# A change to a kernel

A Trainium2 kernel in raw Bass. Each change is traced through the code before it is run; then its result is given, and at the end why.

## The inputs

The reference program's inputs, by name, type and shape:

~~~text
x: float32 [2, 1024, 256]
ctx_1024: float32 [2, 77, 256]
mask_BxS2_bk0: bool [2, 77]
g_xattn: float32 [1]
g_ffn: float32 [1]
L0_xattn_W: float32 [256, 256]
L0_xattn_b: float32 [256]
L0_ffn_w_router: float32 [256, 8]
L0_ffn_fc1_w: float32 [8, 256, 512]
L0_ffn_fc2_w: float32 [8, 256, 256]
L0_ffn_gate_w: float32 [256, 512]
L0_ffn_up_w: float32 [256, 512]
L0_ffn_down_w: float32 [512, 256]
~~~

## The kernel

This version passes the check below. Parts that the changes do not touch are left out, as marked.

~~~python
import concourse.bass as bass
from concourse import mybir
from contextlib import ExitStack
F32 = mybir.dt.float32
F32R = mybir.dt.float32r
BF16 = mybir.dt.bfloat16
I32 = mybir.dt.int32
U8 = mybir.dt.uint8
ALU = mybir.AluOpType
ACT = mybir.ActivationFunctionType
X = mybir.AxisListType.X
P = 128
B, S, D = 2, 1024, 256
J = 77
# ... lines 15 to 17 left out
NT = TOK // P
TB = S // P
NG = 8
GT = NT // NG
GN = GT * P
K = D // P
# ... lines 24 to 30 left out
ROW = D + 4
# ... lines 32 to 34 left out
EPS = 1e-5
SCH = 6
WCH = 3 * E
CHUNKS = SCH + WCH
SLOTS = 4
LOADS = 8
SMALL = 2 + K + K * E
NH = 2
HT = NT // NH
# ... lines 44 to 52 stand in the diff
    parts = nc.dram_tensor("parts", [2 * TOK, D], F32).ap()
    x_v = x.rearrange("b (p t) d -> b p t d", t=TB)
    out_v = out.rearrange("b (p t) d -> b p t d", t=TB)
    parts_v = parts.rearrange("(k b p t) d -> k b p t d", k=2, b=B, t=TB)
    with ExitStack() as ctx:
        here = [16640]
        def at_byte(name, shape, dt, byte):
            return nc.alloc_sbuf_tensor_at(name, shape, dt, offset=byte)
        def sb(name, shape, dt=F32):
# ... lines 62 to 65 left out
            h = at_byte(name, shape, dt, here[0])
            here[0] += (n + 31) // 32 * 32
            return h
        def sem(name):
            return ctx.enter_context(nc.semaphore(name))
        ew_hi_at = here[0]
        ew_hi = sb("ew_hi", [P, WCH, 512], F32R)
        ew_lo_at = here[0]
        ew_lo = sb("ew_lo", [P, WCH, 512], F32R)
        sw_at = here[0]
        sw_hi = sb("sw_hi", [P, SCH, 512], F32R)
        sw_lo = sb("sw_lo", [P, SCH, 512], F32R)
        acc = sb("acc", [P, NT, D])
        hrows_at = here[0]
        hrows = sb("hrows", [P, NT, ROW])
        ht_hi_at = here[0]
        ht_hi = sb("ht_hi", [P, K, TOK], F32R)
# ... lines 83 to 103 stand in the diff
        lgx = at_byte("lgx", [P, HT, 2 * E], F32, a3)
        lg = at_byte("lg", [P, HT, E], F32, a3 + 512)
        qa = at_byte("qa", [P, HT, E], F32, a3 + 768)
        oh = at_byte("oh", [P, 2, HT, E], F32, a3 + 1024)
        place = at_byte("place", [P, HT, E], F32, a3 + 1536)
        q = at_byte("q", [P, 2, HT, E], F32, a3 + 1792)
        cmp9 = at_byte("cmp9", [P, N_TILES, E + 1], F32, a3 + 4096)
        cmp9b = at_byte("cmp9b", [P, N_TILES, E + 1], F32, a3 + 4096 + 1408)
        m_xt_hi = at_byte("m_xt_hi", [P, 2, D], F32R, ht_hi_at)
        m_xt_lo = at_byte("m_xt_lo", [P, 2, D], F32R, ht_hi_at + 2048)
        y_out = at_byte("y_out", [P, SLOTS, D], F32, ht_hi_at + 8192)
        low_buf = at_byte("low_buf", [P, NT, D], F32, ew_hi_at)
        high_buf = at_byte("high_buf", [P, NT, D], F32, ew_hi_at + 16384)
        ident = sb("ident", [P, P])
        ones = sb("ones", [P, P], BF16)
        before = sb("before", [P, P], BF16)
# ... lines 120 to 125 left out
        half = sb("half", [P, GT * 2])
        st1 = sb("st1", [P, NT, 6])
        mv1 = sb("mv1", [P, NT, 2])
        nm1 = sb("nm1", [P, NT])
        ve1 = sb("ve1", [P, NT])
        rs1 = sb("rs1", [P, NT])
# ... lines 132 to 139 left out
        s_inv = sb("s_inv", [P, NT])
# ... lines 141 to 165 left out
        w_t = sb("w_t", [P, N_TILES])
        pad_rows = sb("pad_rows", [P, ROW])
        assert here[0] <= 229376, here[0]
        bank = [ctx.enter_context(nc.psum_tensor(f"bank{i}", [P, 512], F32)) for i in range(8)]
        GU = ((bank[0], bank[1]), (bank[2], bank[3]))
# ... lines 171 to 180 stand in the diff
        x_in = [sem(f"x_in{g}") for g in range(NG)]
        small_in, wt_in, yT_in, y_in, mask_in = (sem(n) for n in ("small_in", "wt_in", "yT_in", "y_in", "mask_in"))
        chunk_in = [sem(f"chunk_in{i}") for i in range(CHUNKS // 2)]
        tile_in = [sem(f"tile_in{i}") for i in range(LOADS)]
        part_out = [sem(f"part_out{i}") for i in range(SLOTS)]
        low_in = [sem(f"low_in{g}") for g in range(NS)]
        high_in = [sem(f"high_in{g}") for g in range(NS)]
        def after(eng, name, value):
            if not (isinstance(value, int) and value <= 0):
                eng.wait_ge(s[name], value)
# ... lines 191 to 196 left out
        def batch_of(g):
            return g // (NG // B)
        def chunk_bufs(i):
            c = ORDER[i]
            raw_, hi_, lo_ = (sw_raw, sw_hi, sw_lo) if c < SCH else (ew_raw, ew_hi, ew_lo)
            c = c if c < SCH else c - SCH
            return raw_[:, c, :], hi_[:, c, :], lo_[:, c, :]
        def by_pool(i):
            return i < IN_A or i in MID
# ... lines 206 to 213 stand in the diff
        block = ctx.enter_context(nc.Block())
        @block.sync
        def _(sp):
            def load_x(g):
                b, t = g // (NG // B), GT * (g % (NG // B))
                sp.dma_start(acc[:, GT * g:GT * g + GT, :], x_v[b, :, t:t + GT, :]).then_inc(x_in[g], 16)
# ... lines 220 to 226 left out
            for i in range(0, CHUNKS, 2):
                c = ORDER[i]
                to = sw_raw[:, c:c + 2, :] if c < SCH else ew_raw[:, c - SCH:c - SCH + 2, :]
                sp.dma_start(to, chunks[c:c + 2].rearrange("c p n -> p c n")).then_inc(chunk_in[i // 2], 16)
            after(sp, "const_r", 6)
# ... lines 232 to 254 left out
            for g in range(NS - 1):
                after(sp, "done", g + 1)
                b, t = g // (NS // B), ST * (g % (NS // B))
                sp.dma_start(out_v[b, :, t:t + ST, :], acc[:, ST * g:ST * g + ST, :]).then_inc(s["outs"], 16)
            after(sp, "dn_added", TOK // P)
            sp.dma_start(out_v[B - 1, :, TB - 2:TB, :], acc[:, NT - 2:NT, :]).then_inc(s["outs"], 16)
# ... lines 261 to 264 left out
        def _(pool):
            pool.memset(ident[:], 0.0).then_inc(s["const_i"], 1)
            pool.memset(half[:], -0.5).then_inc(s["const_m"], 1)
            pool.wait_ge(s["const_i"], 1)
            pool.affine_select(out=ident[:], in_=ident[:], compare_op=ALU.not_equal, fill=1.0, base=0,
                               pattern=[[-1, P]], channel_multiplier=1).then_inc(s["const_i"], 1)
            pool.wait_ge(s["const_m"], 1)
            pre = {"1": 0, "2": 0}
            def rstd(which, sl, ve, mv, nm, rs):
                n = sl.stop - sl.start
                pool.tensor_scalar(ve[:, sl], mv[:, sl, 1], EPS, None, ALU.add).then_inc(s["pre" + which], 1)
                pool.tensor_scalar(nm[:, sl], mv[:, sl, 0], -1.0, None, ALU.mult).then_inc(s["pre" + which], 1)
                pre[which] += 2
                pool.wait_ge(s["pre" + which], pre[which])
                return pool.tensor_tensor(out=rs[:, sl], in0=ve[:, sl], in1=half[:, 0:n], op=ALU.pow)
            def rstd_first(g0, g1):
                pool.wait_ge(s["mean1"], g1)
                rstd("1", slice(GT * g0, GT * g1), ve1, mv1, nm1, rs1).then_inc(s["rstd1"], g1 - g0)
            def norm_first(g):
                after(pool, "rstd1", g + 1)
                after(pool, "xt_ps", g - 1)
                for j in range(GT):
                    i = GT * g + j
                    pool.tensor_scalar(xn[g % 2][:, j, :], acc[:, i, :], nm1[:, i:i + 1], rs1[:, i:i + 1],
                                       ALU.add, ALU.mult).then_inc(s["xn_ready"], 1)
            def rstd_second(g):
                pool.wait_ge(s["mean2"], g + 1)
                sl = slice(GT * g, GT * g + GT)
# ... lines 293 to 300 stand in the diff
            pool.wait_ge(s["const_c"], 1)
            pool.affine_select(out=before[:], in_=ones[:], compare_op=ALU.is_gt, fill=0.0, base=0,
                               pattern=[[1, P]], channel_multiplier=-1).then_inc(s["const_c"], 1)
            for t_, step_, n_, base_, by_row in ((e_m8, 1, E, -E, 0), (e_reg, REGION, E, 0, 0),
                                                 (tix, 1, N_TILES, 0, 0), (e9, 1, E + 1, 0, 0),
                                                 (down3, -1, SLOTS, SLOTS - 1, 0)):
                pool.iota(t_[:], pattern=[[step_, n_]], base=base_, channel_multiplier=by_row,
                          allow_small_or_imprecise_dtypes=True).then_inc(s["const_c"], 1)
            pool.iota(hrows[:, :, D].rearrange("p (b t) -> p b t", b=B), pattern=[[S, B], [1, TB]], base=0,
                      channel_multiplier=TB, allow_small_or_imprecise_dtypes=True).then_inc(s["const_r"], 1)
            pool.memset(pad_rows[:, 0:D], 0.0).then_inc(s["const_r"], 1)
            pool.memset(pad_rows[:, D:D + 1], NOWHERE).then_inc(s["const_r"], 1)
            pool.memset(pad_rows[:, D + 1:ROW], 0.0).then_inc(s["const_r"], 3)
            def weight_fields(h):
                sl = slice(HT * h, HT * h + HT)
                after(pool, "tg_half", 2)
                after(pool, "w_tanh", h + 1)
                pool.tensor_scalar(hrows[:, sl, D + 2], wsm[:, 3, sl], tgh[:, 0:1], tgh[:, 0:1], ALU.mult, ALU.add)\
                    .then_inc(s["fields"], 1)
                pool.tensor_scalar(hrows[:, sl, D + 3], wsm[:, 3, sl], tgh[:, 1:2], None, ALU.mult)\
                    .then_inc(s["fields"], 1)
            def scatter(h, n0, n1):
                if n0 == 0:
                    after(pool, "h_ready", HT * (h + 1))
                    after(pool, "fields", 2 * (h + 1))
                    after(pool, "low_expert", h + 1)
                    after(pool, "const_r", 6)
                    after(pool, "slots", h + 1)
                for n in range(n0, n1):
                    k, i = n % 2, n // 2
                    pool.indirect_dma_start(
                        out=rows, out_offset=bass.IndirectOffsetOnAxis(ap=slot[:, h, k, i:i + 1], axis=0),
                        in_=hrows[:, HT * h + i, :], in_offset=None, bounds_check=PAD_ROW - 1, oob_is_err=False,
# ... lines 334 to 363 stand in the diff
                pool.indirect_dma_start(
                    out=parts, out_offset=bass.IndirectOffsetOnAxis(ap=dst[:, t:t + 1], axis=0),
                    in_=y_out[:, t % SLOTS, :], in_offset=None, bounds_check=2 * TOK - 1, oob_is_err=False,
                ).then_inc(part_out[t % SLOTS], 16)
        @block.scalar
# ... lines 369 to 380 stand in the diff
                hi(chunk_bufs(i)[1], chunk_bufs(i)[0], "chunk_h")
# ... lines 382 to 387 stand in the diff
                    a.activation(yp[:, o, :], bank[7][:, o * B * J:(o + 1) * B * J], ACT.Relu, bias=bcol[:, o:o + 1])\
                        .then_inc(s["yp_r"], 1)
# ... lines 390 to 396 stand in the diff
                    after(a, "xp_ps", K * g + o + 1)
                    a.activation(xp[g % 2][:, o, :], BP[o][:, 0:GN], ACT.Relu, bias=bcol[:, o:o + 1])\
                        .then_inc(s["xp"], 1)
            def softmax_exp(g):
                after(a, "sc_max", g + 1)
                for j in range(GT):
                    i = GT * g + j
                    a.activation(s_in[g % 2][:, j, :], s_in[g % 2][:, j, :], ACT.Exp, bias=s_max[:, i:i + 1],
                                 accum_out=s_sum[:, i:i + 1]).then_inc(s["sc_exp"], 1)
# ... lines 406 to 412 stand in the diff
                    i = GT * g + j
                    a.activation(hrows[:, i, 0:D], acc[:, i, :], ACT.Identity, bias=nb2[:, i:i + 1],
                                 scale=rs2[:, i:i + 1]).then_inc(s["h_ready"], 1)
            def turn_h(g):
                after(a, "hT_ps", g + 1)
                hi(ht_hi[:, :, g * GN:(g + 1) * GN], bank[5][:].rearrange("p (k n) -> p k n", k=K), "ht_h")
            def silu(n):
                after(a, "gate_ps", n + 1)
                after(a, "act_l", n - 1)
                a.activation(act[:, n % 2, :], GU[n % 2][0][:], ACT.Silu).then_inc(s["sil"], 1)
            def silu_hi(n):
                after(a, "prod", n + 1)
                after(a, "dn_ps", n - 1)
                hi(act_hi[:, n % 2, :], act[:, n % 2, :], "act_h")
            def weight_tanh(h):
                sl = slice(HT * h, HT * h + HT)
# ... lines 429 to 438 stand in the diff
                    softmax_exp(t - 1)
# ... lines 440 to 445 stand in the diff
                    cut_hi(i)
                done += chunks_at(t)
            norm_second(NG - 3)
            turn_h(NG - 3)
            weight_tanh(0)
# ... lines 451 to 454 left out
            silu(1)
            silu_hi(0)
            turn_h(NG - 2)
            silu_hi(1)
            norm_second(NG - 1)
# ... lines 460 to 471 stand in the diff
                silu_hi(n)
            def m_x(t, p):
                after(a, "xT_ps", t + 1)
                after(a, "h1_ps", t - 1)
                hi(m_xt_hi[:, p, :], M_X[:, 0:D], "xT_h")
# ... lines 477 to 480 left out
            def m_a(t, p):
                after(a, "aT_ps", t + 1)
                after(a, "y2_ps", t - 1)
                hi(act_hi[:, p, 0:I], M_A[:, 0:I], "aT_h")
            def m_y(t, p):
# ... lines 486 to 489 left out
                a.activation(y_out[:, t % SLOTS, :], M_Y[p][:, 0:D], ACT.Identity, scale=w_t[:, t:t + 1])\
# ... lines 491 to 518 left out
            a.dma_start(out_v[B - 1, :, TB - ST:TB - 2, :], acc[:, NT - ST:NT - 2, :]).then_inc(s["outs"], 16)
        @block.vector
        def _(v):
            TT, TS, STT = v.tensor_tensor, v.tensor_scalar, v.scalar_tensor_tensor
            def lo(out_, in_, hi_, name):
                return TT(out_, in_, hi_.bitcast(F32), ALU.subtract).then_inc(s[name], 1)
            def stats_first(g):
                v.wait_ge(x_in[g], 16)
                for j in range(GT):
                    v.bn_stats(st1[:, GT * g + j, :], acc[:, GT * g + j, :]).then_inc(s["stats1"], 1)
                v.wait_ge(s["stats1"], GT * g + GT)
                for j in range(GT):
                    ins = v.bn_aggr(mv1[:, GT * g + j, :], st1[:, GT * g + j, :])
                ins.then_inc(s["mean1"], 1)
            def softmax_in(g):
                after(v, "sc_ps", g + 1)
                after(v, "eT_ps", g - 1)
                TT(s_in[g % 2][:], bank[2][:, 0:GT * J].rearrange("p (t j) -> p t j", t=GT),
                   bc_mid(mbias[:, batch_of(g), :], GT), ALU.add).then_inc(s["sc_in"], 1)
                after(v, "sc_in", g + 1)
                v.tensor_reduce(s_max[:, GT * g:GT * g + GT], s_in[g % 2][:], X, ALU.max, negate=True)\
                    .then_inc(s["sc_max"], 1)
            def softmax_out(g):
                sl = slice(GT * g, GT * g + GT)
                after(v, "sc_exp", GT * (g + 1))
                v.reciprocal(s_inv[:, sl], s_sum[:, sl]).then_inc(s["s_inv"], 1)
                after(v, "s_inv", g + 1)
                TS(s_coef[:, sl], s_inv[:, sl], tg[:, 0:1], None, ALU.mult).then_inc(s["coef"], 1)
            def residual(g):
                after(v, "mt_ps", g + 1)
                after(v, "coef", g + 1)
                for j in range(GT):
                    i = GT * g + j
                    STT(out=acc[:, i, :], in0=bank[4][:, j * D:j * D + D], scalar=s_coef[:, i:i + 1], in1=acc[:, i, :],
                        op0=ALU.mult, op1=ALU.add).then_inc(s["resid"], 1)
            def stats_second(g):
                for j in range(GT):
                    after(v, "resid", GT * g + j + 1)
                    v.bn_stats(st2[:, GT * g + j, :], acc[:, GT * g + j, :]).then_inc(s["stats2"], 1)
                after(v, "stats2", GT * g + GT)
# ... lines 559 to 564 stand in the diff
                lo(ht_lo[:, :, sl], bank[5][:].rearrange("p (k n) -> p k n", k=K), ht_hi[:, :, sl], "ht_l")
            def product(n):
                after(v, "sil", n + 1)
                after(v, "up_ps", n + 1)
                TT(act[:, n % 2, :], act[:, n % 2, :], GU[n % 2][1][:], ALU.mult).then_inc(s["prod"], 1)
            def product_lo(n):
                after(v, "act_h", n + 1)
                after(v, "dn_ps", n - 1)
                lo(act_lo[:, n % 2, :], act[:, n % 2, :], act_hi[:, n % 2, :], "act_l")
            def add_down(g):
                after(v, "dn_ps", FC * g + FC if g < NS - 1 else 0)
                for j in range(ST):
                    i = ST * g + j
                    if g == NS - 1:
                        after(v, "last_ps", j // 2 + 1)
# ... lines 580 to 586 stand in the diff
            lo(wr[:, :, E:2 * E], wr_raw, wr[:, :, 0:E], "wr_l")
            after(v, "tanh_g", 1)
            TS(tgh[:, 0:1], tg[:, 1:2], 0.5, None, ALU.mult).then_inc(s["tg_half"], 1)
            TS(tgh[:, 1:2], tg[:, 1:2], -1.0 / TOK, None, ALU.mult).then_inc(s["tg_half"], 1)
            n = {"rt": 0, "tb": 0}
# ... lines 592 to 595 left out
            def read_logits(h):
                after(v, "lg_ps", (NG // NH) * (h + 1))
                lp = bank[6][:, HT * h * 2 * E:HT * (h + 1) * 2 * E].rearrange("p (t e) -> p t e", e=2 * E)
                v.tensor_copy(lgx[:], lp).then_inc(s["lg_read"], 1)
            def top(h, k):
                sl = slice(HT * h, HT * h + HT)
                then(v.tensor_reduce(mx[:, k, sl], lg[:], X, ALU.max))
                then(TT(qa[:], lg[:], bc_last(mx[:, k, sl], E), ALU.is_equal))
                then(TT(qa[:], qa[:], bc_mid(e_m8[:], HT), ALU.mult))
                then(v.tensor_reduce(idx[:, k, sl], qa[:], X, ALU.min))
                then(TT(oh[:, k], bc_mid(e_m8[:], HT), bc_last(idx[:, k, sl], E), ALU.is_equal))
# ... lines 607 to 610 left out
            def second_choice(h):
                sl = slice(HT * h, HT * h + HT)
                then(STT(out=lg[:], in0=oh[:, 0], scalar=-BIG, in1=lg[:], op0=ALU.mult, op1=ALU.add))
                top(h, 1)
                TT(pick[:, sl, :], oh[:, 0], oh[:, 1], ALU.add).then_inc(s["picked"], 1)
            def weigh(h):
                sl = slice(HT * h, HT * h + HT)
                after(v, "picked", h + 1)
                TT(wsm[:, 0, sl], idx[:, 0, sl], idx[:, 1, sl], ALU.is_lt).then_inc(s["wts"], 1)
                TT(wsm[:, 1, sl], mx[:, 0, sl], mx[:, 1, sl], ALU.subtract).then_inc(s["wts"], 1)
                TT(hrows[:, sl, D + 1], idx[:, 0, sl], idx[:, 1, sl], ALU.min).then_inc(s["low_expert"], 1)
                after(v, "wts", 3 * h + 2)
                STT(out=wsm[:, 2, sl], in0=wsm[:, 0, sl], scalar=-0.5, in1=wsm[:, 1, sl], op0=ALU.add, op1=ALU.mult)\
                    .then_inc(s["wts"], 1)
            def slots(h, ps):
                after(v, "rank_ps", h + 1)
                rk = ps[:, 0:HT * E].rearrange("p (t e) -> p t e", e=E)
                TT(place[:], rk, bc_mid(e_reg[:], HT), ALU.add).then_inc(s["placed"], 1)
                after(v, "placed", h + 1)
                then(TT(q[:].rearrange("p k t e -> p k (t e)"), oh[:].rearrange("p k t e -> p k (t e)"),
                        bc_mid(place[:].rearrange("p t e -> p (t e)"), 2), ALU.mult))
# ... lines 632 to 667 stand in the diff
            weigh(0)
            softmax_in(NG - 1)
            slots(0, bank[7])
            residual(NG - 2)
# ... lines 672 to 677 stand in the diff
            product_lo(0)
            product(1)
            turn_h(NG - 2)
            product_lo(1)
            product(2)
            turn_h(NG - 1)
# ... lines 684 to 693 left out
            slots(1, bank[5])
            v.tensor_copy(cnt[:], bank[5][:, HT * E:(HT + 1) * E]).then_inc(s["tb"], 1)
# ... lines 696 to 711 left out
            for k in range(2):
                TS(turns_f[:, k, :], down3[:], cum[:, 3, E - 2 + k:E - 1 + k], None, ALU.add).then_inc(s["tb"], 1)
# ... lines 714 to 718 left out
            TS(turns_n[:], turns_i[:], 2, 4, ALU.arith_shift_right, ALU.logical_shift_left).then_inc(s["tiles_known"], 1)
            then(TT(cmp9[:, :, 0:E], bc_mid(cum[:, 3, :], N_TILES), bc_last(tix[:], E), ALU.is_le), "tb")
            then(v.tensor_reduce(t_exp[:], cmp9[:, :, 0:E], X, ALU.add), "tb")
            TS(t_w[:], t_exp[:], float(E - 1), None, ALU.min).then_inc(s["tiles_known"], 1)
            TS(t_expm[:], t_exp[:], -float(E), None, ALU.add).then_inc(s["t_expm"], 1)
# ... lines 724 to 745 left out
            def m_dst(t):
# ... lines 747 to 749 left out
                TS(dst_tmp[:, t:t + 1], hrows[:, i, D + 1:D + 2], t_expm[:, t:t + 1], float(TOK),
                   ALU.not_equal, ALU.mult).then_inc(s["dst_t"], 1)
                after(v, "dst_t", t + 1)
                TT(dst[:, t:t + 1], dst_tmp[:, t:t + 1], hrows[:, i, D:D + 1], ALU.add).then_inc(s["dst_f"], 1)
                STT(out=w_t[:, t:t + 1], in0=dst_tmp[:, t:t + 1], scalar=hrows[:, i, D + 3:D + 4],
                    in1=hrows[:, i, D + 2:D + 3], op0=ALU.mult, op1=ALU.add).then_inc(s["w_f"], 1)
            def m_prod(t, p):
                after(v, "m_sil", t + 1)
                TT(act[:, p, 0:I], act[:, p, 0:I], M_H[p][:, I:2 * I], ALU.mult).then_inc(s["m_prod"], 1)
# ... lines 759 to 781 left out
            def add_low(g):
# ... lines 783 to 785 left out
                TT(acc[:, sl, :], acc[:, sl, :], low_buf[:, sl, :], ALU.add).then_inc(s["low_added"], 1)
            def add_high(g):
# ... lines 788 to 790 left out
                TT(acc[:, sl, :], acc[:, sl, :], high_buf[:, sl, :], ALU.add).then_inc(s["done"], 1)
# ... lines 792 to 805 left out
            after(v, "done", NS)
            add_down(NS - 1)
        @block.tensor
        def _(pe):
            both = lambda h, l, *ix: (h[ix], l[ix])
            full_ = slice(None)
            def mm3(ps, lhs, rhs, n, first=True, last=True, lone=True):
                i, total, ins = 0, 3 * n, None
                for k in range(n):
                    (lh, ll), (rh, rl) = lhs(k), rhs(k)
                    for a, b in ((lh, rh), (lh, rl), (ll, rh)):
                        ins = pe.matmul(ps, a, b, start=first and i == 0, stop=last and i == total - 1,
# ... lines 818 to 849 stand in the diff
                b = batch_of(g)
                for j in range(GT):
                    for k in range(K):
                        ins = pe.matmul(bank[2][:, j * J:(j + 1) * J], xp[g % 2][:, k, j * P:j * P + P],
                                        yp[:, k, b * J:(b + 1) * J], start=k == 0, stop=k == K - 1)
# ... lines 855 to 871 stand in the diff
                after(pe, "ht_l", g)
                for k in range(K):
                    for j in range(GT):
                        ins = pe.transpose(bank[5][:, k * GN + j * P:k * GN + j * P + P],
                                           hrows[:, GT * g + j, k * P:(k + 1) * P], ident[:])
                ins.then_inc(s["hT_ps"], 1)
            def router(g):
                after(pe, "ht_l", g + 1)
                for j in range(GT):
                    i = GT * g + j
                    at_ = i * 2 * E
                    for k in range(K):
                        pe.matmul(bank[6][:, at_:at_ + 2 * E], ht_hi[:, k, i * P:(i + 1) * P], wr[:, k, :],
                                  start=k == 0, stop=False, skip_group_check=True)
                        ins = pe.matmul(bank[6][:, at_:at_ + E], ht_lo[:, k, i * P:(i + 1) * P], wr[:, k, 0:E],
                                        start=False, stop=k == K - 1, skip_group_check=True)
                ins.then_inc(s["lg_ps"], 1)
            def rank_in_tile(h, ps):
                here_ = HT * h
                pe.matmul(ps[:, 0:HT * E], before[:], pick[:, here_:here_ + HT, :].rearrange("p t e -> p (t e)"),
                          start=True, stop=False, skip_group_check=True)
            def rank_past(h, ps, j):
                t0, t1 = max(0, j + 1 - HT * h), HT + 1 if h == NH - 1 else HT
                return pe.matmul(ps[:, t0 * E:t1 * E].rearrange("p (t e) -> p t e", e=E), ones[:],
                                 bc_mid(pick[:, j, :], t1 - t0), start=False, stop=t1 == t0 + 1, skip_group_check=True)
            def rank_first(ps):
                after(pe, "picked", 1)
                rank_in_tile(0, ps)
                for j in range(HT - 1):
                    ins = rank_past(0, ps, j)
                ins.then_inc(s["rank_ps"], 1)
            def gate_up(n):
                g, f = n // FC, n % FC
                after(pe, "ht_l", (SN // GN) * (g + 1))
                after(pe, "chunk_lp", 4)
                after(pe, "prod", n - 1)
                for ps, c, name in ((GU[n % 2][0], 0, "gate_ps"), (GU[n % 2][1], 2, "up_ps")):
                    if n == 0 and c == 2:
# ... lines 910 to 916 stand in the diff
            def gate_up_down(n, m):
                g, f = n // FC, n % FC
                e, b = m // FC, m % FC
                after(pe, "ht_l", (SN // GN) * (g + 1))
                after(pe, "prod", n - 1)
                fs, gs = slice(f * P, f * P + P), slice(g * SN, (g + 1) * SN)
# ... lines 923 to 926 left out
                for i, (k, x_, y_) in enumerate(rest):
                    ins = pe.matmul(gate[:], x_[:, k, fs], y_[:, k, gs], start=i == 0, stop=i == len(rest) - 1,
                                    skip_group_check=True)
                    if i == len(rest) - 1:
                        ins.then_inc(s["gate_ps"], 1)
                    if n == 5:
                        if i == 0:
                            rank_in_tile(1, bank[5])
                        for j in range(3 * i, min(3 * i + 3, NT)):
                            ins = rank_past(1, bank[5], j)
# ... lines 937 to 940 left out
                for i, (k, x_, y_) in enumerate(rest):
                    ins = pe.matmul(up[:], x_[:, 2 + k, fs], y_[:, k, gs], start=i == 0, stop=i == len(rest) - 1,
                                    skip_group_check=True)
                    if i == len(rest) - 1:
                        ins.then_inc(s["up_ps"], 1)
                    for j2 in (2 * i, 2 * i + 1):
                        j, way = j2 // 3, j2 % 3
                        a_, w_ = ((act_hi, sw_hi), (act_hi, sw_lo), (act_lo, sw_hi))[way]
                        ins = pe.matmul(BD[e][j // 2][:, (j % 2) * D:(j % 2) * D + D], a_[:, m % 2, j * P:j * P + P],
                                        w_[:, 4 + b // 2, (b % 2) * D:(b % 2) * D + D],
                                        start=b == 0 and j % 2 == 0 and way == 0, stop=b == FC - 1 and way == 2,
                                        skip_group_check=True)
                ins.then_inc(s["dn_ps"], 1)
            def down_may_write(g, f):
                if f == 0 and g == 1:
                    after(pe, "tb", 1)
                elif f == 0:
                    after(pe, "dn_added", ST * (g - 1))
            def down(n):
                g, f = n // FC, n % FC
                after(pe, "chunk_lp", SCH)
                after(pe, "act_l", n + 1)
                down_may_write(g, f)
                for j in range(ST):
                    ins = mm3(BD[g][j // 2][:, (j % 2) * D:(j % 2) * D + D],
                              lambda k: both(act_hi, act_lo, full_, n % 2, slice(j * P, j * P + P)),
                              lambda k: both(sw_hi, sw_lo, full_, 4 + f // 2, slice((f % 2) * D, (f % 2) * D + D)),
                              1, first=f == 0 and j % 2 == 0, last=f == FC - 1, lone=False)
                    if n == UNITS - 1 and j % 2 == 1:
# ... lines 970 to 979 stand in the diff
                    scores(t - 1)
                if t == 0:
                    after(pe, "yp_r", K)
# ... lines 983 to 992 stand in the diff
                    matched(t - 1)
            scores(NG - 1)
            turn_h(NG - 3)
            after(pe, "xp", K * NG)
# ... lines 997 to 999 left out
            turn_e(NG - 1)
            after(pe, "sc_in", NG)
            gate_up(1)
            router(NG - 3)
            turn_h(NG - 2)
            gate_up(2)
            router(NG - 2)
            turn_h(NG - 1)
            after(pe, "resid", NT)
# ... lines 1009 to 1036 left out
            def m_down(t, p, e):
                after(pe, "aT_l", t + 1)
                after(pe, "y_sb", t - 1)
                mm3(M_Y[p][:, 0:D], lambda k: both(act_hi, act_lo, full_, p, slice(k * P, k * P + P)),
                    lambda k: weights(e, 2, k * D, k * D + D), K).then_inc(s["y2_ps"], 1)
# ... lines 1042 to 1117 left out
~~~

## The check

Each version is built for the chip and then run in the instruction-level simulator with its race detector on. The run must end, and the outputs must be finite and agree with the reference within bounds. A version can fail by a data race, a semaphore race, a deadlock, NaN or inf, wrong values, a read of memory that it has not written, or a refusal by the build. The simulator fills memory that was never written with NaN and refuses most reads of bytes that still belong to an earlier tile. The race detector takes semaphore waits and drains, with what follows from them, as order. Queue order serves between TensorE's matmuls and transposes, except in the row-tile case below; on another engine it does not order a compute instruction's write after an earlier compute instruction's read, whatever the distance. It also counts as data races, when nothing orders them, two engines on one PSUM bank and 32-partition quadrant, reads included; two matmuls from different row tiles of one tiling mode into one bank and quadrant; and two Pool instructions in which different Q7 cores both read or both write the same 16 partitions, the cores being counted from each operand's start partition. A wait on an engine's compute instruction covers its earlier compute instructions. Most reads of SBUF or PSUM bytes last written under another tensor's name are refused, padding included.

## Change 1, to the kernel above

~~~diff
--- before.py
+++ after.py
@@ -44,9 +44,8 @@
 IN_A = 7
 HELD = 3
 U0 = UNITS - HELD
-BY_DVE = range(IN_A, IN_A + 4)
-MID = tuple(BY_DVE.stop + 2 * i for i in range(4))
-LATER = {3: 1, 4: 1, 5: 1, 6: 1, 7: 1, 8: 2, 9: 2, 10: 3, 11: 3}
+MID = tuple(IN_A + 2 * i for i in range(5))
+LATER = {3: 1, 4: 1, 5: 2, 6: 2, 7: 2, 8: 2, 9: 2, 10: 3, 11: 3}
 ORDER = list(range(SCH + 8)) + list(range(SCH + 12, CHUNKS)) + list(range(SCH + 8, SCH + 12))
 def build(nc, x, ctx_t, ctx_in, mask, small, W_t, chunks, out):
     rows = nc.dram_tensor("rows", [PAD_ROW + P, ROW], F32).ap()
@@ -83,21 +82,29 @@
         ht_lo_at = here[0]
         ht_lo = sb("ht_lo", [P, K, TOK], F32R)
         act = sb("act", [P, 2, 512])
+        act_hi_at = here[0]
         act_hi = sb("act_hi", [P, 2, 512], F32R)
+        act_lo_at = here[0]
         act_lo = sb("act_lo", [P, 2, 512], F32R)
         sw_raw = at_byte("sw_raw", [P, SCH, 512], F32, sw_at + SCH * 2048)
         ew_raw = at_byte("ew_raw", [P, WCH, 512], F32, ew_lo_at)
         a1 = ew_hi_at + 12 * 2048
         xn = [at_byte(f"xn{i}", [P, GT, D], F32, a1 + 2048 * i) for i in range(2)]
-        xt = [at_byte(f"xt{i}", [P, K, GN], F32, a1 + 4096 + 2048 * i) for i in range(2)]
+        xt_hi = [at_byte(f"xt_hi{i}", [P, K, GN], F32R, a1 + 4096 + 2048 * i) for i in range(2)]
+        xt_lo = [at_byte(f"xt_lo{i}", [P, K, GN], F32R, act_lo_at + 2048 * i) for i in range(2)]
         xp = [at_byte(f"xp{i}", [P, K, GN], F32, a1 + 8192 + 2048 * i) for i in range(2)]
         wt = at_byte("wt", [P, K, D], F32, a1 + 12288)
-        y_sb_ = at_byte("y_ctx", [J, B, D], F32, a1 + 14336)
+        wt_hi = at_byte("wt_hi", [P, K, D], F32R, act_hi_at)
+        wt_lo = at_byte("wt_lo", [P, K, D], F32R, act_hi_at + 2048)
+        y_raw = at_byte("y_raw", [J, B, D], F32, a1 + 14336)
+        y_lo = at_byte("y_lo", [J, B, D], F32R, a1 + 14336)
+        y_hi = at_byte("y_hi", [J, B, D], F32R, ew_hi_at + 6 * 2048)
         yT = at_byte("yT", [P, K, B * J], F32, a1 + 16384)
         yp = at_byte("yp", [P, K, B * J], F32, a1 + 17664)
         a2 = a1 + 18944
         s_in = [at_byte(f"s_in{i}", [P, GT, J], F32, a2 + 640 * i) for i in range(2)]
-        eT = [at_byte(f"eT{i}", [J, GN], F32, a2 + 1280 + 1024 * i) for i in range(2)]
+        eT_hi = [at_byte(f"eT_hi{i}", [J, GN], F32R, a2 + 1280 + 1024 * i) for i in range(2)]
+        eT_lo = [at_byte(f"eT_lo{i}", [J, GN], F32R, ew_hi_at + 7 * 2048 + 1024 * i) for i in range(2)]
         mbias = at_byte("mbias", [P, B, J], F32, a2 + 3328)
         mrow = at_byte("mrow", [P, B, J], U8, a2 + 3968)
         a3 = ew_hi_at + 8 * 2048
@@ -171,10 +178,10 @@
         BD = ((bank[4], bank[7]), (bank[5], bank[6]), (bank[4], bank[7]), (bank[5], bank[6]))
         BP = (bank[1], bank[7])
         M_H, M_Y, M_A, M_X = (bank[0], bank[1]), (bank[4], bank[7]), bank[3], bank[2]
-        names = """const_i const_c const_r const_m stats1 mean1 pre1 rstd1 xn_ready yp_ps yp_r tanh_g tg_half mask_b wr_h wr_l
-            xt_ps xt xp_ps xp sc_ps sc_in sc_max sc_exp eT_ps eT mt_ps s_inv coef resid stats2 mean2 pre2 pow2 rstd2 h_ready
+        names = """const_i const_c const_r const_m stats1 mean1 var_first pre1 rstd1 xn_ready yp_ps yp_r tanh_g tg_half mask_b wr_h wr_l
+            xt_ps xt_h xt_l wt_h wt_l y_h y_l xp_ps xp sc_ps sc_in sc_max sc_exp eT_ps eT_h eT_l mt_ps s_inv coef resid stats2 mean2 pre2 pow2 rstd2 h_ready
             hT_ps ht_h ht_l lg_ps lg_read rt picked rank_ps placed wts low_expert w_sign w_tanh fields slots t_expm scattered pads tb tiles_known
-            chunk_h chunk_lp chunk_lv gate_ps up_ps chunk_hv sil prod act_h act_l dn_ps dn_added
+            chunk_h chunk_lp chunk_lv gate_ps up_ps sil prod act_h act_l dn_ps dn_added
             xT_ps xT_h xT_l h1_ps m_sil m_prod aT_ps aT_h aT_l y2_ps y_sb dst_t dst_f w_f
             low_added done last_ps outs""".split()
         s = {n: sem(n) for n in names}
@@ -206,8 +213,7 @@
         def chunks_at(slot_):
             return 1 if 1 <= slot_ <= IN_A else 0
         def cut_lo(eng, i):
-            if i not in BY_DVE:
-                after(eng, "chunk_h", i + 1 if i < IN_A else i + 1 - len(BY_DVE))
+            after(eng, "chunk_h", i + 1)
             raw_, hi_, lo_ = chunk_bufs(i)
             eng.tensor_tensor(out=lo_, in0=raw_, in1=hi_.bitcast(F32), op=ALU.subtract)\
                 .then_inc(s["chunk_lp" if by_pool(i) else "chunk_lv"], 1)
@@ -293,8 +299,8 @@
                 rstd("2", sl, ve2, mv2, nm2, rs2).then_inc(s["pow2"], 1)
                 pool.wait_ge(s["pow2"], g + 1)
                 pool.tensor_tensor(out=nb2[:, sl], in0=nm2[:, sl], in1=rs2[:, sl], op=ALU.mult).then_inc(s["rstd2"], 1)
-            rstd_first(0, 1)
-            norm_first(0)
+            after(pool, "var_first", 1)
+            pool.tensor_tensor(out=rs1[:, 0:GT], in0=ve1[:, 0:GT], in1=half[:, 0:GT], op=ALU.pow).then_inc(s["rstd1"], 1)
             rstd_first(1, 2)
             pool.memset(ones[:], 1.0).then_inc(s["const_c"], 1)
             norm_first(1)
@@ -334,30 +340,40 @@
                     ).then_inc(s["scattered"], 16)
             done = 0
             for t in range(NG):
-                if t in (1, 2, 3):
-                    rstd_first(2 * t, 2 * t + 2)
-                if 2 <= t + 1 < NG:
-                    norm_first(t + 1)
+                if t == 0:
+                    rstd_first(2, 4)
+                    norm_first(2)
+                if t == 1:
+                    norm_first(3)
+                    rstd_first(4, 6)
+                if 3 <= t + 1 < NG - 1 and t > 1:
+                    norm_first(t + 2)
+                if t == 2:
+                    rstd_first(6, 8)
+                for i in range(done, done + chunks_at(t - 1)):
+                    cut_lo(pool, i)
+                done += chunks_at(t - 1)
                 if 0 <= t - 2:
                     rstd_second(t - 2)
-                for i in range(done, done + chunks_at(t)):
-                    cut_lo(pool, i)
-                done += chunks_at(t)
+            for i in range(done, IN_A):
+                cut_lo(pool, i)
             weight_fields(0)
             scatter(0, 0, 2)
             rstd_second(NG - 2)
             scatter(0, 2, 4)
             rstd_second(NG - 1)
-            scatter(0, 4, 10)
+            scatter(0, 4, 8)
             cut_lo(pool, MID[0])
-            scatter(0, 10, 2 * HT)
+            scatter(0, 8, 12)
             cut_lo(pool, MID[1])
+            scatter(0, 12, 2 * HT)
+            cut_lo(pool, MID[2])
             weight_fields(1)
             scatter(1, 0, 6)
-            cut_lo(pool, MID[2])
-            scatter(1, 6, 12)
             cut_lo(pool, MID[3])
-            scatter(1, 12, 2 * HT)
+            scatter(1, 6, 11)
+            cut_lo(pool, MID[4])
+            scatter(1, 11, 2 * HT)
             for t in range(N_TILES):
                 after(pool, "dst_f", t + 1)
                 after(pool, "y_sb", t + 1)
@@ -369,12 +385,12 @@
         def _(a):
             a.dma_start(wt[:], W_t).then_inc(wt_in, 16)
             a.dma_start(yT[:], ctx_t).then_inc(yT_in, 16)
-            a.dma_start(y_sb_[:], ctx_in).then_inc(y_in, 16)
+            a.dma_start(y_raw[:], ctx_in).then_inc(y_in, 16)
             def hi(out_, in_, name):
                 return a.activation(out_, in_, ACT.Identity).then_inc(s[name], 1)
             def cut_hi(i):
                 a.wait_ge(chunk_in[i // 2], 16)
-                if i == BY_DVE.stop:
+                if i == IN_A:
                     after(a, "mt_ps", NG)
                 if i == CHUNKS - 4:
                     after(a, "tiles_known", 3)
@@ -382,6 +398,11 @@
             a.wait_ge(small_in, 16)
             a.activation(tg[:], sm[:, 0:2], ACT.Tanh).then_inc(s["tanh_g"], 1)
             hi(wr[:, :, 0:E], wr_raw, "wr_h")
+            a.wait_ge(wt_in, 16)
+            hi(wt_hi[:], wt[:], "wt_h")
+            def cut_context():
+                a.wait_ge(y_in, 16)
+                hi(y_hi[:], y_raw[:], "y_h")
             def context_relu():
                 after(a, "yp_ps", 1)
                 for o in range(K):
@@ -390,7 +411,7 @@
             def copy_xt(g):
                 after(a, "xt_ps", g + 1)
                 after(a, "xp_ps", K * (g - 1))
-                hi(xt[g % 2][:], bank[0][:], "xt")
+                hi(xt_hi[g % 2][:].rearrange("p k n -> p (k n)"), bank[0][:], "xt_h")
             def project_relu(g):
                 after(a, "sc_ps", g - 1)
                 for o in range(K):
@@ -406,7 +427,7 @@
             def copy_eT(g):
                 after(a, "eT_ps", g + 1)
                 after(a, "mt_ps", g - 1)
-                hi(eT[g % 2][:], bank[3][0:J, 0:GN], "eT")
+                hi(eT_hi[g % 2][:], bank[3][0:J, 0:GN], "eT_h")
             def norm_second(g):
                 after(a, "rstd2", g + 1)
                 for j in range(GT):
@@ -429,10 +450,10 @@
                 after(a, "wts", 3 * (h + 1))
                 a.activation(wsm[:, 3, sl], wsm[:, 2, sl], ACT.Tanh).then_inc(s["w_tanh"], 1)
             done = 0
+            copy_xt(0)
+            context_relu()
+            cut_context()
             for t in range(NG):
-                copy_xt(t)
-                if t == 0:
-                    context_relu()
                 if 0 <= t - 3:
                     norm_second(t - 3)
                 if 0 <= t - 1:
@@ -440,6 +461,8 @@
                 project_relu(t)
                 if 0 <= t - 1:
                     copy_eT(t - 1)
+                if t + 1 < NG:
+                    copy_xt(t + 1)
                 if 0 <= t - 3:
                     turn_h(t - 3)
                 for i in range(done, done + chunks_at(t)):
@@ -460,12 +483,12 @@
             silu(2)
             turn_h(NG - 1)
             silu_hi(2)
-            i = BY_DVE.stop
+            i = IN_A
             for n in range(3, U0 - 1):
                 if n == 5:
                     weight_tanh(1)
                 silu(n)
-                more = 3 if n == 4 else 2
+                more = 3 if n < 8 else 2
                 for j in range(i, i + more):
                     cut_hi(j)
                 i += more
@@ -559,6 +582,13 @@
                 for j in range(GT):
                     ins = v.bn_aggr(mv2[:, GT * g + j, :], st2[:, GT * g + j, :])
                 ins.then_inc(s["mean2"], 1)
+            def turn_x(g):
+                after(v, "xt_h", g + 1)
+                lo(xt_lo[g % 2][:].rearrange("p k n -> p (k n)"), bank[0][:],
+                   xt_hi[g % 2][:].rearrange("p k n -> p (k n)"), "xt_l")
+            def turn_e(g):
+                after(v, "eT_h", g + 1)
+                lo(eT_lo[g % 2][:], bank[3][0:J, 0:GN], eT_hi[g % 2][:], "eT_l")
             def turn_h(g):
                 after(v, "ht_h", g + 1)
                 sl = slice(g * GN, (g + 1) * GN)
@@ -580,7 +610,18 @@
                     STT(out=acc[:, i, :], in0=BD[g][j // 2][:, (j % 2) * D:(j % 2) * D + D], scalar=tg[:, 1:2],
                         in1=acc[:, i, :], op0=ALU.mult, op1=ALU.add).then_inc(s["dn_added"], 1)
             stats_first(0)
+            v.wait_ge(s["mean1"], 1)
+            TS(ve1[:, 0:GT], mv1[:, 0:GT, 1], EPS, None, ALU.add).then_inc(s["var_first"], 1)
+            v.wait_ge(s["rstd1"], 1)
+            for j in range(GT):
+                TS(xn[0][:, j, :], acc[:, j, :], mv1[:, j, 0:1], rs1[:, j:j + 1], ALU.subtract, ALU.mult)\
+                    .then_inc(s["xn_ready"], 1)
             stats_first(1)
+            after(v, "wt_h", 1)
+            lo(wt_lo[:], wt[:], wt_hi[:], "wt_l")
+            turn_x(0)
+            stats_first(2)
+            stats_first(3)
             v.wait_ge(mask_in, 16)
             TS(mbias[:], mrow[:], -BIG, None, ALU.mult).then_inc(s["mask_b"], 1)
             after(v, "wr_h", 1)
@@ -632,36 +673,39 @@
                 then(v.tensor_reduce(slotf[:], q[:], X, ALU.add))
                 v.tensor_copy(slot[:, h], slotf[:]).then_inc(s["slots"], 1)
             def cut_later(u):
-                mine = [i for i in range(BY_DVE.stop, CHUNKS) if i not in MID]
+                mine = [i for i in range(IN_A, CHUNKS) if i not in MID]
                 first = sum(m for w, m in LATER.items() if w < u)
                 for i in mine[first:first + LATER.get(u, 0)]:
                     cut_lo(v, i)
-                    after(v, "chunk_lv", len(BY_DVE) + mine.index(i) + 1)
-            def cut_both(i):
-                v.wait_ge(chunk_in[i // 2], 16)
-                raw_, hi_, _ = chunk_bufs(i)
-                v.tensor_copy(hi_, raw_).then_inc(s["chunk_hv"], 1)
-                after(v, "chunk_hv", BY_DVE.index(i) + 1)
-                cut_lo(v, i)
+                    after(v, "chunk_lv", mine.index(i) + 1)
             for t in range(NG):
                 if 0 <= t - 2:
                     residual(t - 2)
-                    stats_second(t - 2)
                 if 0 <= t - 1:
                     if t == 1:
                         after(v, "mask_b", 1)
                     softmax_in(t - 1)
-                if t in (0, 1, 2):
-                    stats_first(2 * t + 2)
-                    stats_first(2 * t + 3)
-                if 0 <= t - 3 < len(BY_DVE):
-                    cut_both(BY_DVE[t - 3])
+                if 0 <= t - 2:
+                    stats_second(t - 2)
+                if t == 1:
+                    after(v, "y_h", 1)
+                    lo(y_lo[:], y_raw[:], y_hi[:], "y_l")
                 if t == NG - 1:
                     after(v, "const_c", 7)
                     read_logits(0)
                     first_choice(0)
                 if 0 <= t - 1:
                     softmax_out(t - 1)
+                    turn_e(t - 1)
+                if t == 1:
+                    stats_first(6)
+                if t + 1 < NG:
+                    turn_x(t + 1)
+                if t == 0:
+                    stats_first(4)
+                    stats_first(5)
+                if t == 2:
+                    stats_first(7)
                 if 0 <= t - 3:
                     turn_h(t - 3)
             second_choice(0)
@@ -672,6 +716,7 @@
             stats_second(NG - 2)
             turn_h(NG - 3)
             softmax_out(NG - 1)
+            turn_e(NG - 1)
             product(0)
             residual(NG - 1)
             stats_second(NG - 1)
@@ -818,32 +863,29 @@
                                         skip_group_check=not lone)
                         i += 1
                 return ins
-            after(pe, "const_i", 2)
-            for _ in range(14):
-                pe.matmul(bank[2][:, 0:P], ident[:], ident[:], start=True, stop=True)
-            pe.wait_ge(wt_in, 16)
-            pe.wait_ge(yT_in, 16)
-            for o in range(K):
-                for k in range(K):
-                    ins = pe.matmul(bank[7][:, o * B * J:(o + 1) * B * J], wt[:, k, o * P:o * P + P], yT[:, k, :],
-                                    start=k == 0, stop=k == K - 1)
-            ins.then_inc(s["yp_ps"], 1)
+            def project_context():
+                pe.wait_ge(wt_in, 16)
+                pe.wait_ge(yT_in, 16)
+                for o in range(K):
+                    for k in range(K):
+                        ins = pe.matmul(bank[7][:, o * B * J:(o + 1) * B * J], wt[:, k, o * P:o * P + P], yT[:, k, :],
+                                        start=k == 0, stop=k == K - 1)
+                ins.then_inc(s["yp_ps"], 1)
             def turn_x(g):
                 after(pe, "xn_ready", GT * (g + 1))
-                after(pe, "xt", g)
+                after(pe, "xt_l", g)
                 for k in range(K):
                     for j in range(GT):
                         ins = pe.transpose(bank[0][:, k * GN + j * P:k * GN + j * P + P],
                                            xn[g % 2][:, j, k * P:(k + 1) * P], ident[:])
                 ins.then_inc(s["xt_ps"], 1)
             def project(g):
-                after(pe, "xt", g + 1)
+                after(pe, "wt_l", 1)
+                after(pe, "xt_l", g + 1)
                 after(pe, "xp", K * g)
                 for o in range(K):
-                    for k in range(K):
-                        ins = pe.matmul(BP[o][:, 0:GN], wt[:, k, o * P:o * P + P], xt[g % 2][:, k, :],
-                                        start=k == 0, stop=k == K - 1)
-                    ins.then_inc(s["xp_ps"], 1)
+                    mm3(BP[o][:, 0:GN], lambda k: both(wt_hi, wt_lo, full_, k, slice(o * P, o * P + P)),
+                        lambda k: both(xt_hi[g % 2], xt_lo[g % 2], full_, k, full_), K).then_inc(s["xp_ps"], 1)
             def scores(g):
                 after(pe, "xp", K * (g + 1))
                 after(pe, "sc_in", g)
@@ -855,17 +897,19 @@
                 ins.then_inc(s["sc_ps"], 1)
             def turn_e(g):
                 after(pe, "sc_exp", GT * (g + 1))
-                after(pe, "eT", g)
+                after(pe, "eT_l", g)
                 for j in range(GT):
                     ins = pe.transpose(bank[3][0:J, j * P:(j + 1) * P], s_in[g % 2][:, j, :], ident[:])
                 ins.then_inc(s["eT_ps"], 1)
             def matched(g):
-                after(pe, "eT", g + 1)
+                after(pe, "y_l", 1)
+                after(pe, "eT_l", g + 1)
                 after(pe, "resid", GT * g)
                 b = batch_of(g)
                 for j in range(GT):
-                    ins = pe.matmul(bank[4][:, j * D:j * D + D], eT[g % 2][:, j * P:j * P + P], y_sb_[:, b, :],
-                                    start=True, stop=True)
+                    ins = mm3(bank[4][:, j * D:j * D + D],
+                              lambda k: both(eT_hi[g % 2], eT_lo[g % 2], full_, slice(j * P, j * P + P)),
+                              lambda k: both(y_hi, y_lo, full_, b, full_), 1)
                 ins.then_inc(s["mt_ps"], 1)
             def turn_h(g):
                 after(pe, "h_ready", GT * (g + 1))
@@ -910,7 +954,7 @@
                         after(pe, "const_c", 2)
                         rank_first(bank[7])
                     if n == 1 and c == 2:
-                        after(pe, "eT", NG)
+                        after(pe, "eT_l", NG)
                         matched(NG - 1)
                     mm3(ps[:], lambda k: both(sw_hi, sw_lo, full_, c + k, slice(f * P, f * P + P)),
                         lambda k: both(ht_hi, ht_lo, full_, k, slice(g * SN, (g + 1) * SN)), K).then_inc(s[name], 1)
@@ -970,10 +1014,12 @@
                         ins.then_inc(s["last_ps"], 1)
                 if n < UNITS - 1:
                     ins.then_inc(s["dn_ps"], 1)
+            after(pe, "const_i", 2)
+            for _ in range(14):
+                pe.matmul(bank[2][:, 0:P], ident[:], ident[:], start=True, stop=True)
+            turn_x(0)
+            project_context()
             for t in range(NG):
-                turn_x(t)
-                if t == 1:
-                    pe.wait_ge(y_in, 16)
                 if t == 4:
                     after(pe, "wr_l", 1)
                 if 0 <= t - 1:
@@ -983,10 +1029,12 @@
                 if t == NG - 1:
                     router(t - 4)
                 project(t)
+                if t + 1 < NG:
+                    turn_x(t + 1)
+                if 0 <= t - 3:
+                    turn_h(t - 3)
                 if 0 <= t - 1:
                     turn_e(t - 1)
-                if 0 <= t - 3:
-                    turn_h(t - 3)
                 if 0 <= t - 4 and t < NG - 1:
                     router(t - 4)
                 if 0 <= t - 1:
~~~

### Trace

1. Hunks in order.
 - Constants: `BY_DVE` goes, `MID` becomes 7, 9, 11, 13, 15, `LATER` changes.
 - Tensors: `xt`, `eT`, `wt` and the context gain hi/lo F32R forms over `act_hi`, `act_lo` and `ew_hi` chunks 6 and 7.
 - Names: `var_first` and the `_h`/`_l` semaphores come; `xt`, `eT`, `chunk_hv` go.
 - `cut_lo` always waits on `chunk_h`.
 - Pool: group 0's normalisation leaves; loop and scatters are reordered.
 - ScalarE: `wt_h`, `cut_context`, `copy_xt` one group ahead, new cut counts.
 - VectorE: group 0's xn, `turn_x`, `turn_e`, `y_lo`; `cut_both` goes.
 - TensorE: `mm3` in `project` and `matched`, loop reordered.

2. Chunk counts. The printed shapes give E=8 (`lgx` is 512 bytes for HT=8), so CHUNKS=30; FC=4, NS=4, UNITS=16, U0=13. ScalarE cuts i=0..6 in the t loop. From 7, n=3..7 gives 15 and n=8..11 gives 8, ending at 30. `mine` has 23-5=18 entries and `LATER` sums to 1+1+2+2+2+2+2+3+3=18. Pool takes 7+5=12. All 30 are covered. Limits by unit: u=3 needs 8 (ScalarE reaches 9), u=5 needs 12 and 14 (reaches 15), u=6 needs 16 and 17 (reaches 18), u=7 needs 19 (reaches 21), u=11 needs 29. No cut asks for a later unit's chunk.

3. Do new aliases clash? `xt_lo` is 2×256×4=2048 bytes, twice, filling the 4096 of `act_lo`. `wt_hi` and `wt_lo` fill `act_hi`. `eT_lo` ends at 8×2048, exactly `a3`. `y_hi` sits in ew chunk 6, which is i=12; chunk 7 is i=13. Loop cuts touch only ew chunk 0 (i=6), and `if i == IN_A: after(a, "mt_ps", NG)` stands before i=7. By then every `matched` has finished, so `y_hi` and `eT_lo` are dead. Nothing in `sb` grows.

4. Can `silu_hi(0)` overwrite `wt_hi` while `project(7)` reads it? ScalarE passed `after(a, "xp_ps", K * g + o + 1)` with g=7, o=1, so all 16 projections were done. `product_lo` waits on `act_h`, which carries the same order to `act_lo` over `xt_lo`. `wt_lo` on VectorE is covered through `wt_l`, which `project` awaited. Reads of `act_hi` follow its own writes.

5. `y_lo` lies on `y_raw`. ScalarE reads `y_raw` after `y_in`; VectorE waits `y_h`, then subtracts in place element for element. TensorE waits `y_l`. Each name is written before it is read.

6. Group 0's start. VectorE: `stats_first(0)`, wait `mean1` 1, `ve1`, `var_first`. Pool waits that and raises to the power with `half`, whose `const_m` it already awaited, then `rstd1`=1. VectorE waits 1 and writes `xn[0]`, raising `xn_ready` to 2. Group 0 no longer adds to `pre1`, but `pre["1"]` also starts at 0, so the next call waits 2 and gets 2.

7. `xn_ready` now has two incrementing engines. Can Pool's increments satisfy `turn_x(0)`'s wait for 2? `norm_first(1)` follows `rstd_first(1, 2)`, which waits `mean1` 2; that comes from `stats_first(1)`, queued on VectorE behind both xn writes. A wait on an engine's compute instruction covers its earlier compute instructions, so Pool's increments come third and fourth. The single-source read of 1 on `rstd1` is similarly safe.

8. Is VectorE's later write of `acc` group 0 ordered after its own xn read? `residual(0)` waits `mt_ps` 1, downstream of `turn_x(0)`, which awaited `xn_ready` 2. `norm_first(2)` overwrites `xn[0]` only after `xt_ps` 1.

9. PSUM bank 0. ScalarE reads after `xt_ps`; VectorE reads after `xt_h`; TensorE rewrites after `xt_l`. No two readers overlap. Bank 3 follows `eT_ps`, `eT_h`, `eT_l` likewise, and `gate_up(1)`'s write of bank 3 is behind `after(pe, "eT_l", NG)`. `gate_up(0)` writes bank 0 after `project(7)` awaited `xt_l` 8. Bank 7: `project(0)` stands behind `after(pe, "yp_r", K)`. The Trainium skill's PSUM page asks for guarding by bank and quadrant, and these waits do that.

10. Reuse of the pairs. `copy_xt(g)` waits `xp_ps` K*(g-1), one increment per o, so `project(g-2)` is done; VectorE's `xt_lo[g%2]` inherits that through `xt_h`. `copy_eT(g)` waits `mt_ps` g-1, and `eT_lo` inherits it through `eT_h`.

11. Deadlock, early slots. Pool t=0 needs `mean1` 4: `stats_first(3)` follows VectorE `turn_x(0)`, fed by ScalarE `copy_xt(0)` and TensorE `turn_x(0)`. Pool t=1 needs 6: `stats_first(5)` follows `turn_x(1)`, whose xn came from `norm_first(1)`. Pool t=2 needs 8: `stats_first(7)` follows `turn_x(3)`, whose xn came from Pool t=1. Norms 4, 5, 6, 7 occur at t=2, 3, 4, 5; each finds `rstd1` high enough.

12. Middle slot t=4. TensorE: `scores(3)`, `project(4)`, `turn_x(5)`, `turn_h(1)`, `turn_e(3)`, `router(0)`, `matched(3)`. `project(4)` uses `xt_l` 5 from VectorE t=3. `turn_h(1)` needs ScalarE's `norm_second(1)`, from Pool t=3's `rstd_second(1)`, from VectorE t=3. `turn_e(3)` needs `softmax_exp(3)`, fed by VectorE's `softmax_in(3)`, which waits only for `residual(2)` on `matched(2)` from t=3. ScalarE then copies `eT`, `xt` and h in the order TensorE can supply. VectorE's order agrees, and Pool's cuts lag one slot.

13. Last slot and tail. At t=7 `router(3)` precedes `project(7)` and needs `ht_l` 4 from t=6, so `read_logits(0)` is fed. Afterwards VectorE's `turn_e(7)` waits `eT_h` 8. `copy_eT(7)` and group 7's exponential stand in omitted lines, as does `gate_up(0)`; the printed part shows no cycle, since `eT_l` 8 blocks only after `gate_up(1)`'s gate half. Pool's MID cuts 7, 9, 11 come from n=3 and 4, before `w_tanh` 2 at n=5; 13 and 15 come at n=5.

14. Operands. `mm3` gets F32R on both sides, written as F32R by ScalarE and VectorE. The subtractions have one PSUM input. Shapes are [128,128]×[128,256] and [77,128]×[77,256]; outputs fit one bank, and each group closes before the next opens in `bank[4]`. VectorE's two scalars `mv1` and `rs1` are both fp32.

15. Weighing. No fault is found in the printed lines. The riskiest new access is `y_hi` and `eT_lo` inside `ew_hi`; `if i == IN_A:` with `after(a, "mt_ps", NG)` closes it. The remaining doubt lies in omitted waits on `chunk_lp` and `chunk_lv`. The forecast is that the version should pass.

Verdict before the run: it passes the check (chance of passing: 82 in 100).

### Result

The version passed the check.

## Why change 1 passed

A near version deadlocked:

~~~text
DeadlockException: Deadlock detected!
simulate(): machine quiescent with 15 timeline(s) still parked — deadlock:
  Core 0: PE is stuck at I-4211 (EventSemaphore, just before kernel.py:1066): chunk_lp (Sem163) is 11 and must be >= 12. Everything found on this core that adds to it has run; PL I-1265 (TensorTensor, kernel.py:218) is the last in program order.
  Core 0: DVE is stuck at I-2848 (TensorTensor, kernel.py:799): m_sil (Sem177)
~~~

From that version to this one:

~~~diff
--- before.py
+++ after.py
@@ -179,5 +179,5 @@
         BP = (bank[1], bank[7])
         M_H, M_Y, M_A, M_X = (bank[0], bank[1]), (bank[4], bank[7]), bank[3], bank[2]
-        names = """const_i const_c const_r const_m stats1 mean1 pre1 rstd1 xn_ready yp_ps yp_r tanh_g tg_half mask_b wr_h wr_l
+        names = """const_i const_c const_r const_m stats1 mean1 var_first pre1 rstd1 xn_ready yp_ps yp_r tanh_g tg_half mask_b wr_h wr_l
             xt_ps xt_h xt_l wt_h wt_l y_h y_l xp_ps xp sc_ps sc_in sc_max sc_exp eT_ps eT_h eT_l mt_ps s_inv coef resid stats2 mean2 pre2 pow2 rstd2 h_ready
             hT_ps ht_h ht_l lg_ps lg_read rt picked rank_ps placed wts low_expert w_sign w_tanh fields slots t_expm scattered pads tb tiles_known
@@ -300,4 +300,6 @@
                 pool.wait_ge(s["pow2"], g + 1)
                 pool.tensor_tensor(out=nb2[:, sl], in0=nm2[:, sl], in1=rs2[:, sl], op=ALU.mult).then_inc(s["rstd2"], 1)
+            after(pool, "var_first", 1)
+            pool.tensor_tensor(out=rs1[:, 0:GT], in0=ve1[:, 0:GT], in1=half[:, 0:GT], op=ALU.pow).then_inc(s["rstd1"], 1)
             rstd_first(1, 2)
             pool.memset(ones[:], 1.0).then_inc(s["const_c"], 1)
@@ -361,14 +363,16 @@
             scatter(0, 2, 4)
             rstd_second(NG - 1)
-            scatter(0, 4, 10)
+            scatter(0, 4, 8)
             cut_lo(pool, MID[0])
-            scatter(0, 10, 2 * HT)
+            scatter(0, 8, 12)
             cut_lo(pool, MID[1])
+            scatter(0, 12, 2 * HT)
+            cut_lo(pool, MID[2])
             weight_fields(1)
             scatter(1, 0, 6)
-            cut_lo(pool, MID[2])
-            scatter(1, 6, 12)
             cut_lo(pool, MID[3])
-            scatter(1, 12, 2 * HT)
+            scatter(1, 6, 11)
+            cut_lo(pool, MID[4])
+            scatter(1, 11, 2 * HT)
             for t in range(N_TILES):
                 after(pool, "dst_f", t + 1)
@@ -608,5 +612,5 @@
             stats_first(0)
             v.wait_ge(s["mean1"], 1)
-            TS(rs1[:, 0:GT], mv1[:, 0:GT, 1], EPS, -0.5, ALU.add, ALU.mult).then_inc(s["rstd1"], 1)
+            TS(ve1[:, 0:GT], mv1[:, 0:GT, 1], EPS, None, ALU.add).then_inc(s["var_first"], 1)
             v.wait_ge(s["rstd1"], 1)
             for j in range(GT):
~~~

The easiest place to break is Pool's count of chunk subtractions. The change lengthens `MID` from four entries to five, and `by_pool` sends each of those to `chunk_lp`, while `cut_later` skips all of them on VectorE. Pool makes 7 loop cuts, so only its hand-written tail can supply the other 5. The tail calls `cut_lo(pool, MID[0])` through `cut_lo(pool, MID[4])`, which gives 7 + 5 = 12.

The near version's tail stopped at `MID[3]`: 7 + 4 = 11. Its message says so directly: `chunk_lp (Sem163) is 11 and must be >= 12`, and everything that adds to it has run. TensorE stayed parked, and VectorE waited on `m_sil`. The added `cut_lo(pool, MID[4])` removes that. The blocked wait stands in lines left out; the rule, that a wait ends only if enough increments are issued, comes from the message.

The scheduling is sound too. ScalarE reaches chunk 9 at n=3, 12 at n=4 and 15 at n=5, so `after(eng, "chunk_h", i + 1)` is met for 7, 9, 11, 13 and 15. The aliases in `ew_hi` chunks 6 and 7 are protected by `after(a, "mt_ps", NG)` before chunk 7 is cut.

On a chip. No chip run of this version is shown, and a pass in the simulator leaves that open.

The trace in hindsight. The forecast was right. Step 2 decided it, with "Pool takes 7+5=12", and step 13 placed the five cuts against ScalarE's; the near run confirms that 12 is the number waited for.

Step 12 is false where `softmax_in(3)` "waits only for `residual(2)`": it also waits `sc_ps` 4 and `eT_ps` 2, from `scores(3)` and `turn_e(1)`, both issued earlier on TensorE than `turn_e(3)`. Step 14 is false in "The subtractions have one PSUM input": those for `wt_lo` and `y_lo` have none.

Step 13 rested partly on left-out lines for group 7's exponential and `gate_up(0)`. The pass settles, in the simulator, step 15's doubt about omitted `chunk_lp` and `chunk_lv` waits.

To carry over. When a change moves work items between engines through a list such as `MID`, count the calls written out by hand against the list's length, and compare the semaphore's final value with what its waits need.
